# A change to a kernel

A Trainium2 kernel in raw Bass. Each change is traced through the code before it is run; then its result is given, and at the end why.

## The inputs

From the reference program:

~~~python
kernel_name = 'mk_decoder_preln_d1_seqx_r4_06ee3f'
~~~

The reference program's inputs, by name, type and shape:

~~~text
x: float32 [2, 1024, 256]
ctx_1024: float32 [2, 77, 256]
mask_BxS2_ik0: int32 [2, 77]
L0_attn_W_in: float32 [256, 4096]
L0_attn_b_in: float32 [4096]
L0_attn_W_out: float32 [1024, 256]
L0_attn_b_out: float32 [256]
L0_xattn_Wq: float32 [256, 256]
L0_xattn_bq: float32 [256]
L0_xattn_Wk: float32 [256, 256]
L0_xattn_bk: float32 [256]
L0_xattn_Wv: float32 [256, 256]
L0_xattn_bv: float32 [256]
L0_xattn_Wo: float32 [256, 256]
L0_xattn_bo: float32 [256]
L0_ffn_gate_w: float32 [8, 256]
L0_ffn_rms_w: float32 [256]
L0_ffn_W1: float32 [8, 704, 256]
L0_ffn_W2: float32 [8, 704, 256]
L0_ffn_W3: float32 [8, 256, 704]
~~~

## The kernel

This version passes the check below. Parts that the changes do not touch are left out, as marked.

~~~python
from contextlib import ExitStack
import concourse.bass as bass
from concourse import mybir
ALU = mybir.AluOpType
ACT = mybir.ActivationFunctionType
AX = mybir.AxisListType
F32 = mybir.dt.float32
F32R = mybir.dt.float32r
U32 = mybir.dt.uint32
P = 128
B, T, D = 2, 1024, 256
H, DH = 16, 64
DC = D // P
NT = B * T // P
SB = T // P
HALF = T // 2
G = B * H
PAIRS = G // 2
EPS_D, EPS_LN, EPS_RMS = 1e-4, 1e-5, 1e-6
XH, XD = 16, D // 16
KC = 77
HPB = 4
HPC = XH // DC
LOGITS = ((0, 0, 0, 6), (1, 0, 6, 2), (1, 2, 8, 4), (2, 0, 12, 4))
LBANKS = ((0, 0, 6), (1, 6, 6), (2, 12, 4))
E, DE = 8, 704
NC = -(-DE // P)
DEH = DE // 2
ET = 2 * NT + E
NEG = -1e9
C_ID, C_SEL, C_SCALE, C_ONE, C_LO, C_HM, C_IOTA, C_W = 0, 128, 192, 193, 194, 195, 203, 211
R_TRI, R_ONES, R_POS, R_TILE, R_STEP, R_EXCL, R_SIGN, R_TOK = 0, P, 2 * P, 3 * P, 3 * P + ET, 3 * P + ET + NT, 3 * P + ET + NT + 9 * E, 3 * P + ET + NT + 10 * E
R_W = R_TOK + NT
# ... lines 34 to 57 left out
def program(nc, x, ctx_t, mask, w_in, b_in, w_out, w_x, b_cols, rows_in, gate_w, w1, w2, w3, consts, r_consts, out):
    with ExitStack() as ctx:
        def sb(name, shape, dt=F32):
            return ctx.enter_context(nc.sbuf_tensor(name, shape, dt))
        def psum(name, shape, dt=F32):
            return ctx.enter_context(nc.psum_tensor(name, shape, dt))
        def sem(name):
            return ctx.enter_context(nc.semaphore(name))
        ps_s = psum("ps_s", [P, 2, T])
        ps_o = psum("ps_o", [P, T])
        ps_p = psum("ps_p", [P, T])
        h_t = nc.dram_tensor("h_t", [PAIRS, P, T], F32, kind="Internal").ap()
        y_rows = nc.dram_tensor("y_rows", [NT * P, D], F32, kind="Internal").ap()
        o_rows = nc.dram_tensor("o_rows", [ET * P, D], F32, kind="Internal").ap()
        cst = sb("cst", [P, C_W])
        x_sb = sb("x_sb", [P, NT, D])
        xn_t = sb("xn_t", [P, DC, B * T])
# ... lines 75 to 78 left out
        w_head = sb("w_head", [P, 2, DC, 4 * DH])
        b_qk = sb("b_qk", [P, H])
        b_vg = sb("b_vg", [P, H])
        qk = sb("qk", [P, T])
# ... lines 83 to 89 left out
        vg = sb("vg", [P, 2, T])
        v_aug = sb("v_aug", [P, 2, SB, P])
        wts = sb("wts", [P, 2, SB, T])
        rinv = sb("rinv", [P, T])
        g_r = sb("g_r", [P, T])
        h_pair = sb("h_pair", [P, T])
        eps_d = sb("eps_d", [P, 1])
        eps_ln = sb("eps_ln", [P, 1])
        w_o = sb("w_o", [P, H // 2, D])
        w_x_sb = sb("w_x_sb", [P, 4, DC, D])
        ctx_sb = sb("ctx_sb", [P, DC, B * KC])
        b_qk_x = sb("b_qk_x", [P, 2 * DC])
# ... lines 102 to 134 left out
        room = wts[:].rearrange("p a b t -> p (a b t)")
        room_at = [0]
        def take(n):
            room_at[0] += n
            return room[:, room_at[0] - n:room_at[0]]
# ... lines 140 to 142 left out
        w_end = room_at[0]
# ... lines 144 to 146 left out
        h_sb = take(2 * DE).rearrange("p (s n) -> p s n", s=2)
        h_tt = take(2 * NC * P).rearrange("p (s n t) -> p s n t", s=2, n=NC)
        o_sb = take(2 * D).rearrange("p (s d) -> p s d", s=2)
        room_at[0] = w_end
        oh_lo = take(2 * NT * P).rearrange("p (r s) -> p r s", s=P)
        oh_hi = take(2 * NT * ET).rearrange("p (r e) -> p r e", e=ET)
        rc = take(R_W)
# ... lines 154 to 171 left out
        names = ("x_in", "c_in", "stats_ok", "aggr_ok", "std_ok", "rstd_ok", "xn_ok", "tr_ok", "xnt_ok",
                 "w_even", "w_odd", "qk_proj", "vg_proj", "norm_mm", "v_turned", "s_ready", "av_done",
                 "qk_ok", "hi_ok", "vg_ok", "norms_ok", "norms_hi_ok", "split_ok", "v_ok", "max_ok", "h_ok",
                 "sq_ok", "gr_ok", "sqrt_ok", "ln_ok", "w_ok", "rln_ok", "r_ok", "h_out", "eps_ok",
                 "kv_mm", "k_ok", "kv_ok", "mask_ok", "xb_ok",
                 "ht_in", "y_mm", "pt_mm", "xt_mm", "avx_mm", "q_mm", "ot_mm", "lg_mm", "out_mm", "yt_mm", "gl_mm",
                 "x1_ok", "st_ok", "mv_ok", "xn2_ok", "xnt2_ok", "ptd_ok", "den_ok", "o_ok", "qt_ok", "ot_ok", "l_ok",
# ... lines 179 to 185 left out
        S_ = type("Sems", (), s)
# ... lines 187 to 189 left out
        def rs_rows(par):
            return slice(64, 128) if par == 0 else slice(0, 64)
        def v_rows(par):
            return slice(0, 64) if par == 0 else slice(64, 128)
        @block.sync
        def _(sp):
            sp.dma_start(x_sb[:], x.rearrange("b (n p) d -> p (b n) d", p=P)).then_inc(S_.x_in, 16)
            sp.dma_start(cst[:], consts).then_inc(S_.c_in, 16)
            sp.dma_start(b_qk[:], b_in[0]).then_inc(S_.c_in, 16)
            sp.dma_start(b_vg[:], b_in[1]).then_inc(S_.c_in, 16)
            for c in range(DC):
                sp.dma_start(ctx_sb[:, c], ctx_t[c * P:(c + 1) * P]).then_inc(S_.c_in, 16)
            for k in range(4):
                sp.dma_start(w_x_sb[:, k], w_x[k].rearrange("(c p) n -> p c n", p=P)).then_inc(S_.c_in, 16)
            sp.dma_start(b_qk_x[:], b_cols).then_inc(S_.c_in, 16)
            for k in range(4):
                sp.dma_start(brow[:, k], rows_in[k:k + 1].partition_broadcast(P)).then_inc(S_.c_in, 16)
            sp.dma_start(mask_i[:], mask.partition_broadcast(P)).then_inc(S_.c_in, 16)
            sp.dma_start(gate_sb[:], gate_w.rearrange("(c p) e -> p c e", p=P)).then_inc(S_.c_in, 16)
            sp.dma_start(w_o[:], w_out.rearrange("(q p) n -> p q n", p=P)).then_inc(S_.c_in, 16)
            def load_head(col, par):
                src = w_in.rearrange("(c p) n -> p c n", p=P)[:, :, bass.ds(col, 4 * DH)]
                sp.dma_start(w_head[:, par], src).then_inc((S_.w_even, S_.w_odd)[par], 16)
            def store_pair(p):
                sp.wait_ge(S_.x_in, 16)
                sp.wait_ge(S_.h_ok, 2 * p + 2)
                sp.dma_start(h_t[bass.ds(p, 1)].rearrange("a p t -> p (a t)"), h_pair[:]).then_inc(S_.h_out, 16)
            load_head(0, 0)
            load_head(4 * DH, 1)
            for b in range(B):
                p0 = b * H // 2
                with sp.Fori(max(p0, 1), p0 + H // 2) as p:
                    for par in range(2):
                        sp.wait_ge(S_.vg_proj, 2 * p + par - 1)
                        load_head(((p - p0) * 2 + par) * 4 * DH, par)
                    store_pair(p - 1)
            store_pair(PAIRS - 1)
            sp.wait_ge(S_.h_out, 16 * PAIRS)
            def load_tile(i):
                src = h_t.rearrange("(b q) p t -> b p q t", b=B)[bass.ds((i >> 3) & 1, 1), :, :, bass.ds((i & 7) * P, P)]
                sp.dma_start(h_tile, src.rearrange("b p q t -> p (b q) t")).then_inc(S_.ht_in, 16)
            def store_rows(i):
                sp.wait_ge(S_.x_in, 16)
                sp.wait_ge(S_.y_ok, i + 1)
                sp.dma_start(y_rows[bass.ds(i * P, P)], y_n).then_inc(S_.yr_out, 16)
            def load_expert(e, slot):
                for k, w in enumerate((w1, w2)):
                    sp.dma_start(w12[:, slot, k], w[bass.ds(e, 1)].rearrange("e (c p) n -> p (e c) n", p=P)).then_inc(S_.e_in, 16)
                sp.dma_start(w3_sb[:, slot, 0:NC - 1], w3[bass.ds(e, 1), 0:(NC - 1) * P].rearrange(
                    "e (n p) d -> p (e n) d", p=P)).then_inc(S_.e_in, 16)
                sp.dma_start(w3_sb[0:DE - (NC - 1) * P, slot, NC - 1], w3[bass.ds(e, 1), (NC - 1) * P:DE].rearrange(
                    "e p d -> p (e d)")).then_inc(S_.e_in, 16)
            load_tile(0)
            sp.wait_ge(S_.av_done, G)
            sp.dma_start(rc, r_consts).then_inc(S_.rc_in, 16)
            load_expert(0, 0)
            sp.wait_ge(S_.e_in, 64)
# ... lines 247 to 269 left out
            sp.wait_ge(S_.done, 64)
        @block.tensor
        def _(pe):
            pe.wait_ge(S_.c_in, 272)
            for b in range(B):
                for c in range(DC):
                    for cc in range(DC):
# ... lines 277 to 292 left out
                    mm.then_inc(S_.tr_ok, 1)
            pe.wait_ge(S_.xnt_ok, NT // 4 * DC)
            pe.wait_ge(S_.kv_ok, 1)
            def project(g, p, par, first):
                tok = ((p >> 3) & 1) * T
                pe.wait_ge((S_.w_even, S_.w_odd)[par], 16 * (p + 1))
                if not first:
                    pe.wait_ge(S_.v_ok, g)
                for th in range(2):
                    for c in range(DC):
                        mm = pe.matmul(ps_p[:, th * HALF:(th + 1) * HALF], w_head[:, par, c, 0:P],
                                       xn_t[:, c, bass.ds(tok + th * HALF, HALF)], start=c == 0, stop=c == DC - 1)
                mm.then_inc(S_.qk_proj, 1)
                pe.wait_ge(S_.qk_ok, g + 1)
                for th in range(2):
                    for c in range(DC):
                        mm = pe.matmul(ps_p[:, th * HALF:(th + 1) * HALF], w_head[:, par, c, P:2 * P],
                                       xn_t[:, c, bass.ds(tok + th * HALF, HALF)], start=c == 0, stop=c == DC - 1)
                mm.then_inc(S_.vg_proj, 1)
                pe.wait_ge(S_.vg_ok, g + 1)
                pe.wait_ge(S_.sq_ok, g + 1)
                for th in range(2):
                    mm = pe.matmul(ps_p[64:128, th * HALF:(th + 1) * HALF], cst[:, C_SEL:C_SEL + 64],
                                   qk_sq[:, th * HALF:(th + 1) * HALF], start=True, stop=True)
                mm.then_inc(S_.norm_mm, 1)
                pe.wait_ge(S_.c_in, 272)
                pe.wait_ge(S_.norms_ok, g + 1)
                for b in range(SB):
                    mm = pe.transpose(ps_p[:, b * DH:(b + 1) * DH], vg[0:64, par, b * P:(b + 1) * P],
                                      cst[0:64, C_ID:C_ID + 64])
                mm.then_inc(S_.v_turned, 1)
            def distances(g, b, first):
                if b == 0:
                    pe.wait_ge(S_.split_ok, g + 1)
                if not first or b >= 2:
                    pe.wait_ge(S_.max_ok, 8 * g + b - 1)
                for th in range(2):
                    t = slice(th * HALF, (th + 1) * HALF)
                    pe.matmul(ps_s[:, b % 2, t], ka[:, b * P:(b + 1) * P], qa[:, t], start=True, stop=False)
                    mm = pe.matmul(ps_s[:, b % 2, t], kb[:, b * P:(b + 1) * P], qb[:, t], start=False, stop=True)
                mm.then_inc(S_.s_ready, 1)
            def values(g, par, b, first):
                if b == 0:
                    pe.wait_ge(S_.v_ok, g + 1)
                    if not first:
                        pe.wait_ge(S_.h_ok, g)
                if b % 2 == 0:
                    pe.wait_ge(S_.w_ok, 4 * g + b // 2 + 1)
                for th in range(2):
                    t = slice(th * HALF, (th + 1) * HALF)
                    mm = pe.matmul(ps_o[:, t], v_aug[:, par, b, :], wts[:, par, b, t], start=b == 0, stop=b == SB - 1)
                if b == SB - 1:
                    mm.then_inc(S_.av_done, 1)
            def head(g, p, par, n):
                project(g, p, par, n == 0)
                for b in range(SB):
                    distances(g, b, n == 0)
                    if n >= 1:
                        values(g - 1, 1 - par, b, n == 1)
            head(0, 0, 0, 0)
            head(1, 0, 1, 1)
            with pe.Fori(1, PAIRS) as p:
                head(2 * p, p, 0, 2)
                head(2 * p + 1, p, 1, 2)
            for b in range(SB):
                values(G - 1, 1, b, False)
            bank_a, bank_b, bank_x = ps_o[:, 0:512], ps_o[:, 512:1024], ps_s[:, 1, 512:1024]
            def attn_out(i, part, n):
                if part == 0:
                    if n == 0:
                        pe.wait_ge(S_.h_ok, G)
                    else:
                        pe.wait_ge(S_.x1_ok, i)
                    pe.wait_ge(S_.ht_in, 16 * (i + 1))
                for q in range(part * H // 4, (part + 1) * H // 4):
                    mm = pe.matmul(bank_a[:, 0:D], h_tile[:, q, :], w_o[:, q, :], start=q == 0, stop=q == H // 2 - 1)
                if part:
                    mm.then_inc(S_.y_mm, 1)
# ... lines 371 to 379 left out
            def query(i):
                pe.wait_ge(S_.xnt2_ok, i + 1)
                for c in range(DC):
                    for cc in range(DC):
                        mm = pe.matmul(bank_b[:, c * P:(c + 1) * P], w_x_sb[:, 0, cc, c * P:(c + 1) * P], xn2_t[:, cc, :],
                                       start=cc == 0, stop=cc == DC - 1)
                mm.then_inc(S_.q_mm, 1)
# ... lines 387 to 415 left out
            def turn_o(i):
                pe.wait_ge(S_.o_ok, i + 1)
                for c in range(DC):
                    mm = pe.transpose(bank_x[:, c * P:(c + 1) * P], o_x.rearrange("p h d -> p (h d)")[:, c * P:(c + 1) * P], ident)
                mm.then_inc(S_.ot_mm, 1)
            def x_out(i):
                pe.wait_ge(S_.ot_ok, i + 1)
                for c in range(DC):
                    mm = pe.matmul(bank_x[:, 0:D], o_t[:, c, :], w_x_sb[:, 3, c, :], start=c == 0, stop=c == DC - 1)
                mm.then_inc(S_.out_mm, 1)
            def turn_y(i, queries):
                pe.wait_ge(S_.y_ok, i + 1)
                if queries:
                    pe.wait_ge(S_.qt_ok, i + 3)
                for c in range(DC):
                    mm = pe.transpose(bank_b[:, c * P:(c + 1) * P], y_n[:, c * P:(c + 1) * P], ident)
                mm.then_inc(S_.yt_mm, 1)
            def gates(i):
                pe.wait_ge(S_.yt_ok, i + 1)
                for c in range(DC):
                    mm = pe.matmul(bank_b[:, 0:E], y_tile[:, c, :], gate_sb[:, c, :], start=c == 0, stop=c == DC - 1)
                mm.then_inc(S_.gl_mm, 1)
            def step(t, n, s1=True, s2=True, s3=True, s4=True):
                if s3:
                    turn_p(t - 2, 0, n - 2)
                    turn_p(t - 2, 1, n - 2)
                if s2:
                    turn_x(t - 1, n - 1)
                if s3:
                    turn_p(t - 2, 2, n - 2)
                    turn_p(t - 2, 3, n - 2)
                if s2:
                    query(t - 1)
                    logits(t - 1, n - 1)
                if s3:
                    x_values(t - 2, n - 2)
                if s1:
                    attn_out(t, 0, n)
                if s4:
                    turn_y(t - 3, s2)
                if s3:
                    turn_o(t - 2)
                if s1:
                    attn_out(t, 1, n)
                if s4:
                    gates(t - 3)
                if s3:
                    x_out(t - 2)
# ... lines 464 to 496 left out
                                       w12[:, bass.ds(slot, 1), k, c, j * DEH:(j + 1) * DEH], start=c == 0, stop=c == DC - 1)
                mm.then_inc(S_.ug_mm, 1)
            def turn_h(i, par, lead):
                pe.wait_ge(S_.c_in, 272)
                pe.wait_ge(S_.hm_ok, 2 * i + 2)
                for n in range(NC):
                    m = min(P, DE - n * P)
                    if n == 0 and not lead:
                        pe.wait_ge(S_.hta_ok, i)
                    if n == 4 and not lead:
                        pe.wait_ge(S_.htd_ok, i)
                    mm = pe.transpose(ps_p[0:m, n * P:(n + 1) * P], h_sb[:, par, n * P:n * P + m], ident)
                    if n == 3:
                        mm.then_inc(S_.th_a, 1)
                mm.then_inc(S_.th_b, 1)
# ... lines 512 to 521 left out
            def slot_of(i):
                return pe.value_load(tab_i[0:1, bass.ds(ET + i, 1)], min_val=0, max_val=1)
# ... lines 524 to 549 left out
        def _(dve):
# ... lines 551 to 572 left out
                dve.wait_ge(S_.tr_ok, k + 1)
                dve.tensor_copy(xn_t[:, c, n * 512:(n + 1) * 512],
                                ps_s[:, (k % 4) // 2, (k % 2) * 512:(k % 2) * 512 + 512]).then_inc(S_.xnt_ok, 1)
            dve.wait_ge(S_.c_in, 272)
            dve.tensor_scalar(mask_f[:].rearrange("p b k -> p (b k)"), mask_i[:], NEG, None, ALU.mult)
            dve.wait_ge(S_.kv_mm, 1)
            for b in range(B):
# ... lines 580 to 588 left out
                vv = dve.tensor_tensor(v_x[:, b, :, 0:XD], ps_p[0:KC, HALF + b * D:HALF + (b + 1) * D].rearrange("p (h d) -> p h d", d=XD),
                                       brow[0:KC, 1].rearrange("p (h d) -> p h d", d=XD), ALU.add)
            vv.then_inc(S_.kv_ok, 1)
            def prepare(g, p, par, n):
                first = n == 0
                hd = (p & (H // 2 - 1)) * 2 + par
                dve.wait_ge(S_.qk_proj, g + 1)
                if not first:
                    dve.wait_ge(S_.sq_ok, g)
                    dve.wait_ge(S_.s_ready, 8 * g)
                dve.tensor_scalar(qk[:], ps_p[:], b_qk[:, bass.ds(hd, 1)], cst[:, C_SCALE:C_SCALE + 1],
                                  ALU.add, ALU.mult).then_inc(S_.qk_ok, 1)
                dve.wait_ge(S_.qk_ok, g + 1)
                dve.tensor_copy(qa[0:64], qk[0:64])
                dve.tensor_copy(ka[64:128], qk[64:128]).then_inc(S_.hi_ok, 1)
                dve.tensor_copy(qb[0:64], qk[0:64])
                dve.tensor_copy(ka[0:64], qk[64:128])
                dve.wait_ge(S_.hi_ok, g + 1)
                dve.tensor_tensor(qa[64:128], qk[0:64], qa[0:64], ALU.subtract)
                dve.tensor_tensor(kb[0:64], qk[64:128], ka[64:128], ALU.subtract)
                dve.wait_ge(S_.vg_proj, g + 1)
                if n >= 2:
                    dve.wait_ge(S_.gr_ok, g - 1)
                dve.tensor_scalar(vg[:, par], ps_p[:], b_vg[:, bass.ds(hd, 1)], None, ALU.add).then_inc(S_.vg_ok, 1)
                dve.wait_ge(S_.norm_mm, g + 1)
                dve.tensor_scalar(norms[64:128], ps_p[64:128], cst[64:128, C_ONE:C_ONE + 1], None,
                                  ALU.add).then_inc(S_.norms_ok, 1)
                dve.wait_ge(S_.norms_ok, g + 1)
                dve.tensor_copy(norms_hi[64:128], norms[64:128]).then_inc(S_.norms_hi_ok, 1)
                dve.wait_ge(S_.norms_hi_ok, g + 1)
                dve.scalar_tensor_tensor(out=qb[64:96], in0=norms_hi[64:96].bitcast(F32), scalar=cst[64:96, C_LO:C_LO + 1],
                                         in1=norms[64:96], op0=ALU.mult, op1=ALU.add)
                dve.scalar_tensor_tensor(out=kb[64:96], in0=norms_hi[96:128].bitcast(F32), scalar=cst[96:128, C_LO:C_LO + 1],
                                         in1=norms[96:128], op0=ALU.mult, op1=ALU.add).then_inc(S_.split_ok, 1)
                dve.wait_ge(S_.v_turned, g + 1)
                dve.tensor_copy(v_aug[:, par, :, v_rows(par)],
                                ps_p[:, 0:SB * DH].rearrange("p (b d) -> p b d", d=DH)).then_inc(S_.v_ok, 1)
            def guard(g, par, b):
                dve.wait_ge(S_.s_ready, 8 * g + b + 1)
                dve.tensor_scalar(wts[:, par, b, :], ps_s[:, b % 2, :], 0.0, None, ALU.max).then_inc(S_.max_ok, 1)
            def gate(g, p, par, first):
                dve.wait_ge(S_.gr_ok, g + 1)
                if par == 0 and not first:
                    dve.wait_ge(S_.h_out, 16 * p)
                dve.tensor_tensor(h_pair[v_rows(par)], ps_o[v_rows(par)], g_r[64:128], ALU.mult).then_inc(S_.h_ok, 1)
            def head(g, p, par, n):
                prepare(g, p, par, n)
                if n >= 2:
                    gate(g - 2, p - 1, par, False if not isinstance(p, int) else p == 1)
                for b in range(SB):
                    guard(g, par, b)
            head(0, 0, 0, 0)
            head(1, 0, 1, 1)
            head(2, 1, 0, 2)
            head(3, 1, 1, 2)
            with dve.Fori(2, PAIRS) as p:
                head(2 * p, p, 0, 2)
                head(2 * p + 1, p, 1, 2)
            gate(G - 2, PAIRS - 1, 0, False)
            gate(G - 1, PAIRS - 1, 1, False)
            bank_a, bank_b, bank_x = ps_o[:, 0:512], ps_o[:, 512:1024], ps_s[:, 1, 512:1024]
            def xt(i):
                return x_sb[:, bass.ds(i, 1), :].rearrange("p a d -> p (a d)")
            def residual(i, n):
# ... lines 653 to 655 left out
                else:
                    dve.wait_ge(S_.x1b_ok, i)
                dve.tensor_tensor(x1s[:], xt(i), bank_a[:, 0:D], ALU.add).then_inc(S_.x1_ok, 1)
                dve.wait_ge(S_.x1_ok, i + 1)
                dve.bn_stats(st2[:, 0, :], x1s[:]).then_inc(S_.st_ok, 1)
# ... lines 661 to 665 left out
            def norm_x(i, n):
                dve.wait_ge(S_.r1_ok, i + 1)
                dve.wait_ge(S_.mv_ok, i + 1)
                if n >= 1:
                    dve.wait_ge(S_.xt_mm, i)
                dve.tensor_scalar(xn2, x1s[:], mv2[:, 0, 0:1], r2[:, 0:1], ALU.subtract, ALU.mult).then_inc(S_.xn2_ok, 1)
            def copy_xt(i):
                dve.wait_ge(S_.xt_mm, i + 1)
                dve.tensor_copy(xn2_t.rearrange("p c t -> p (c t)"), bank_b[:, 0:D]).then_inc(S_.xnt2_ok, 1)
            def copy_q(i):
                dve.wait_ge(S_.q_mm, i + 1)
                for c in range(DC):
                    q = dve.tensor_scalar(q_t[:, c], bank_b[:, c * P:(c + 1) * P], b_qk_x[:, c:c + 1], XD ** -0.5, ALU.add, ALU.mult)
                q.then_inc(S_.qt_ok, 1)
# ... lines 680 to 694 left out
            def probs_t(i, k, n):
                dve.wait_ge(S_.pt_mm, 4 * i + k + 1)
                if n >= 1:
                    dve.wait_ge(S_.avx_mm, i)
                dve.tensor_copy(p_t[:, HPB * k:HPB * (k + 1), :].rearrange("p h t -> p (h t)"),
                                ps_p[0:KC, HALF:2 * HALF]).then_inc(S_.ptd_ok, 1)
            def divide(i):
                dve.wait_ge(S_.avx_mm, i + 1)
                av = bank_x[:, 0:XH * (XD + 1)].rearrange("p (h d) -> p h d", d=XD + 1)
                dve.reciprocal(den[:], av[:, :, XD]).then_inc(S_.den_ok, 1)
                dve.wait_ge(S_.den_ok, i + 1)
                dve.tensor_tensor(o_x, av[:, :, 0:XD], den[:].unsqueeze(2).broadcast_to([P, XH, XD]), ALU.mult).then_inc(S_.o_ok, 1)
            def copy_o(i):
                dve.wait_ge(S_.ot_mm, i + 1)
                dve.tensor_copy(o_t.rearrange("p c t -> p (c t)"), bank_x[:, 0:D]).then_inc(S_.ot_ok, 1)
# ... lines 710 to 717 left out
            def moments2(i):
                dve.wait_ge(S_.xb_ok, 1)
                dve.wait_ge(S_.st2_ok, i + 1)
                dve.bn_aggr(mv2[:, 1, :], st2[:, 1, :]).then_inc(S_.mv2_ok, 1)
            def norm_x2(i, n):
                dve.wait_ge(S_.r2_ok, i + 1)
                if n >= 1:
                    dve.wait_ge(S_.base_ok, i)
                dve.tensor_scalar(xin, x2s[:], mv2[:, 1, 0:1], r2[:, 1:2], ALU.subtract, ALU.mult).then_inc(S_.xin_ok, 1)
            def expert_in(i, n):
                dve.wait_ge(S_.r3_ok, i + 1)
                if n >= 1:
                    dve.wait_ge(S_.yr_out, 16 * i)
                dve.scalar_tensor_tensor(out=y_n, in0=xin, scalar=r2[:, 2:3], in1=brow[:, 3], op0=ALU.mult,
                                         op1=ALU.mult).then_inc(S_.y_ok, 1)
            def copy_y(i):
                dve.wait_ge(S_.yt_mm, i + 1)
                dve.tensor_copy(y_tile.rearrange("p c t -> p (c t)"), bank_b[:, 0:D]).then_inc(S_.yt_ok, 1)
            def copy_gates(i):
                dve.wait_ge(S_.gl_mm, i + 1)
                dve.tensor_copy(gl[:, bass.ds(i, 1), :].rearrange("p a e -> p (a e)"), bank_b[:, 0:E]).then_inc(S_.gl_ok, 1)
            def step(t, n, s1=True, s2=True, s3=True, s4=True):
                if s3:
                    probs_t(t - 2, 1, n - 2)
                if s2:
                    copy_xt(t - 1)
                if s4:
                    norm_x2(t - 3, n - 3)
                if s3:
                    probs_t(t - 2, 3, n - 2)
                if s2:
                    copy_q(t - 1)
                if s4:
                    expert_in(t - 3, n - 3)
                if s2:
                    mask_max(t - 1, n - 1)
                if s3:
                    divide(t - 2)
                if s4:
                    copy_y(t - 3)
                if s3:
                    copy_o(t - 2)
                if s1:
                    residual(t, n)
                if s4:
                    copy_gates(t - 3)
                if s3:
                    residual2(t - 2, n - 2)
                if s1:
                    norm_x(t, n)
                if s3:
                    moments2(t - 2)
# ... lines 770 to 851 left out
            def copy_in(i, par, n):
                dve.wait_ge(S_.yt2_mm, i + 1)
                if n >= 2:
                    dve.wait_ge(S_.ug_mm, 2 * i - 2)
                dve.tensor_copy(y_tt[:, par].rearrange("p c t -> p (c t)"), ps_o[:, 0:D]).then_inc(S_.ytt_ok, 1)
            def gated(i, par, j, n):
                dve.wait_ge(S_.silu_ok, 2 * i + j + 1)
                if j == 0 and n >= 2:
                    dve.wait_ge(S_.th_b, i - 1)
                t = slice(j * DEH, (j + 1) * DEH)
                dve.tensor_tensor(h_sb[:, par, t], s_up[:, t], ps_s[:, 1, j * HALF:j * HALF + DEH], ALU.mult).then_inc(S_.hm_ok, 1)
# ... lines 863 to 869 left out
            def expert_tile(i, par, n, last=False):
                gated(i, par, 0, n)
                if n >= 1:
                    copy_h(i - 1, 1 - par, n - 1)
                gated(i, par, 1, n)
                if not last:
                    copy_in(i + 1, 1 - par, n + 1)
# ... lines 877 to 889 left out
            for c in range(4):
                dve.wait_ge((S_.og0, S_.og1, S_.og2, S_.og3)[c], 16 * 2 * NT // 4)
                for k in range(2):
                    for i in range(c * NT // 4, (c + 1) * NT // 4):
                        q = dve.scalar_tensor_tensor(out=x_sb[:, i], in0=o_tok[:, k, i], scalar=pw[:, 3 + k, i:i + 1],
                                                     in1=x_sb[:, i], op0=ALU.mult, op1=ALU.add)
                    q.then_inc(S_.sum_ok if k == 0 else S_.acc_ok, 1)
                    if k == 0:
                        dve.wait_ge(S_.sum_ok, c + 1)
        @block.scalar
        def _(act):
            act.wait_ge(S_.eps_ok, 1)
            act.wait_ge(S_.aggr_ok, 1)
            act.activation(std[:], mean_var[:, :, 1], ACT.Sqrt, bias=eps_ln[:, 0:1]).then_inc(S_.std_ok, 1)
            def chunk(par, c):
                return wts[:, par, 2 * c:2 * c + 2, :].rearrange("p b t -> p (b t)")
            def rows(g, par, first):
                act.wait_ge(S_.av_done, g + 1)
                if not first:
                    act.wait_ge(S_.gr_ok, g)
                act.activation(rinv[64:128], ps_o[rs_rows(par)], ACT.Ln, bias=eps_d[rs_rows(par), 0:1]).then_inc(S_.rln_ok, 1)
                act.wait_ge(S_.rln_ok, g + 1)
                act.activation(rinv[64:128], rinv[64:128], ACT.Exp, scale=-1.0).then_inc(S_.r_ok, 1)
            def head(g, par, n):
                for c in range(4):
                    act.wait_ge(S_.max_ok, 8 * g + 2 * c + 2)
                    act.activation(chunk(par, c), chunk(par, c), ACT.Sqrt).then_inc(S_.sqrt_ok, 1)
                act.preload_act_table_set("natural_log_exp_and_others")
                if n >= 1:
                    rows(g - 1, 1 - par, n == 1)
                def ln(c):
                    act.wait_ge(S_.sqrt_ok, 4 * g + c + 1)
                    act.activation(chunk(par, c), chunk(par, c), ACT.Ln, bias=eps_d[:, 0:1]).then_inc(S_.ln_ok, 1)
                def exp(c):
                    act.wait_ge(S_.ln_ok, 4 * g + c + 1)
                    act.activation(chunk(par, c), chunk(par, c), ACT.Exp, scale=-2.0).then_inc(S_.w_ok, 1)
                ln(0)
                for c in range(4):
                    if c < 3:
                        ln(c + 1)
                    exp(c)
            head(0, 0, 0)
            head(1, 1, 1)
            with act.Fori(1, PAIRS) as p:
                head(2 * p, 0, 2)
                head(2 * p + 1, 1, 2)
            rows(G - 1, 1, False)
            def probs_t(i, k, n):
                act.wait_ge(S_.pt_mm, 4 * i + k + 1)
                if n >= 1:
                    act.wait_ge(S_.avx_mm, i)
                act.activation(p_t[:, HPB * k:HPB * (k + 1), :].rearrange("p h t -> p (h t)"), ps_p[0:KC, 0:HALF],
                               ACT.Copy).then_inc(S_.pta_ok, 1)
            def rstd_of(i, src, dst, scale, eps, logged, ready):
                act.activation(dst, src, ACT.Ln, bias=eps[:, 0:1], scale=scale).then_inc(logged, 1)
                act.wait_ge(logged, i + 1)
                act.activation(dst, dst, ACT.Exp, scale=-0.5).then_inc(ready, 1)
            def step(t, n, s1=True, s2=True, s3=True, s4=True):
                if s3:
                    probs_t(t - 2, 0, n - 2)
                if s4:
                    i = t - 3
                    act.wait_ge(S_.mv2_ok, i + 1)
                    if n >= 4:
                        act.wait_ge(S_.xin_ok, i)
                    rstd_of(i, mv2[:, 1, 1:2], r2[:, 1:2], 1.0, eps_ln, S_.lr2, S_.r2_ok)
                if s3:
                    probs_t(t - 2, 2, n - 2)
                if s4:
                    act.wait_ge(S_.xin_ok, i + 1)
                    if n >= 4:
                        act.wait_ge(S_.y_ok, i)
                    act.activation(sq_junk, xin, ACT.Square, accum_out=r2[:, 3:4]).then_inc(S_.ms_ok, 1)
                    act.wait_ge(S_.ms_ok, i + 1)
                    rstd_of(i, r2[:, 3:4], r2[:, 2:3], 1.0 / D, eps_rms, S_.lr3, S_.r3_ok)
                if s2:
                    act.wait_ge(S_.sub_ok, t)
                    act.activation(lg, lg, ACT.Exp).then_inc(S_.exp_ok, 1)
                if s1:
                    act.wait_ge(S_.mv_ok, t + 1)
                    if n >= 1:
                        act.wait_ge(S_.xn2_ok, t)
                    rstd_of(t, mv2[:, 0, 1:2], r2[:, 0:1], 1.0, eps_ln, S_.lr1, S_.r1_ok)
# ... lines 973 to 980 left out
            def silu(i, j, n):
                act.wait_ge(S_.ug_mm, 2 * i + j + 1)
                if n >= 1:
                    act.wait_ge(S_.hm_ok, 2 * i + j - 1)
                act.activation(s_up[:, j * DEH:(j + 1) * DEH], ps_s[:, 0, j * HALF:j * HALF + DEH],
                               ACT.Silu).then_inc(S_.silu_ok, 1)
            def copy_h(i, par, n):
                act.wait_ge(S_.th_a, i + 1)
                if n >= 2:
                    act.wait_ge(S_.w3_mm, i - 1)
                act.activation(h_tt[:, par, 0:4].rearrange("p n t -> p (n t)"), ps_p[:, 0:4 * P], ACT.Copy).then_inc(S_.hta_ok, 1)
            def copy_out(i, par, k, n):
                act.wait_ge(S_.w3_mm, i + 1)
                if n >= 2:
                    act.wait_ge((S_.os_even, S_.os_odd)[par], 16 * k)
                act.activation(o_sb[:, par], ps_o[:, HALF:HALF + D], ACT.Copy).then_inc(S_.o_ok2, 1)
# ... lines 997 to 1013 left out
        def _(pool):
            def squares(g, first, gated=True):
                pool.wait_ge(S_.qk_ok, g + 1)
                if not first:
                    pool.wait_ge(S_.norm_mm, g)
                if gated:
                    pool.wait_ge(S_.gr_ok, g - 2)
                pool.tensor_tensor(qk_sq[:], qk[:], qk[:], ALU.mult).then_inc(S_.sq_ok, 1)
            def gate_rows(g, par, first, after):
                pool.wait_ge(S_.r_ok, g + 1)
                pool.wait_ge(S_.sq_ok, after)
                if not first:
                    pool.wait_ge(S_.h_ok, g)
                pool.tensor_tensor(g_r[64:128], vg[64:128, par], rinv[64:128], ALU.mult).then_inc(S_.gr_ok, 1)
            pool.wait_ge(S_.xn_ok, 1)
            pool.wait_ge(S_.c_in, 272)
            pool.tensor_tensor(x_sb[:], x_sb[:], brow[:, 0:1].broadcast_to([P, NT, D]), ALU.add).then_inc(S_.xb_ok, 1)
            squares(0, True, gated=False)
            squares(1, False, gated=False)
            squares(2, False, gated=False)
            gate_rows(0, 0, True, 3)
            squares(3, False)
            gate_rows(1, 1, False, 4)
            with pool.Fori(2, PAIRS) as p:
                for par in range(2):
                    squares(2 * p + par, False)
                    gate_rows(2 * p + par - 2, par, False, 2 * p + par + 1)
            gate_rows(G - 2, 0, False, G)
            gate_rows(G - 1, 1, False, G)
            def step(t, s1=True, s2=True, s4=True):
                if s4:
                    i = t - 3
                    x2 = x_sb[:, bass.ds(i, 1), :].rearrange("p a d -> p (a d)")
                    pool.wait_ge(S_.xin_ok, i + 1)
                    pool.tensor_tensor(x2, x2s[:], xin, ALU.add).then_inc(S_.base_ok, 1)
                if s2:
                    pool.wait_ge(S_.lmax_ok, t)
                    pool.tensor_tensor(lg, lg, lmax[:].unsqueeze(2).broadcast_to([P, XH, KC]), ALU.subtract).then_inc(S_.sub_ok, 1)
                if s1:
                    x1 = x_sb[:, bass.ds(t, 1), :].rearrange("p a d -> p (a d)")
                    pool.wait_ge(S_.xn2_ok, t + 1)
                    pool.tensor_tensor(x1, x1s[:], brow[:, 2], ALU.add).then_inc(S_.x1b_ok, 1)
# ... lines 1056 to 1074 left out
            def store(k, par):
                i = 2 * k + par
                pool.wait_ge(S_.tab_ok, 1)
                pool.wait_ge(S_.o_ok2, i + 1)
                pool.dma_start(o_rows[bass.ds(i * P, P)], o_sb[:, par]).then_inc((S_.os_even, S_.os_odd)[par], 16)
# ... lines 1080 to 1096 left out
def kernel(x, ctx_1024, mask_BxS2_ik0, L0_attn_W_in, L0_attn_b_in, L0_attn_W_out, L0_attn_b_out,
# ... lines 1098 to 1122 left out
    args = [nc.dram_tensor(f"in_{n}", v.shape, mybir.dt.from_np(v.dtype), kind="ExternalInput").ap() for n, v in laid_out.items()]
    out = nc.dram_tensor("out_y", (B, T, D), F32, kind="ExternalOutput").ap()
# ... lines 1125 to 1128 left out
~~~

## The check

Each version is built for the chip and then run in the instruction-level simulator with its race detector on. The run must end, and the outputs must be finite and agree with the reference within bounds. A version can fail by a data race, a semaphore race, a deadlock, NaN or inf, wrong values, a read of memory that it has not written, or a refusal by the build. The simulator fills memory that was never written with NaN and refuses most reads of bytes that still belong to an earlier tile.

## Change 1, to the kernel above

~~~diff
--- before.py
+++ after.py
@@ -90,12 +90,12 @@
         vg = sb("vg", [P, 2, T])
         v_aug = sb("v_aug", [P, 2, SB, P])
         wts = sb("wts", [P, 2, SB, T])
+        o_raw = sb("o_raw", [P, T])
         rinv = sb("rinv", [P, T])
         g_r = sb("g_r", [P, T])
         h_pair = sb("h_pair", [P, T])
         eps_d = sb("eps_d", [P, 1])
         eps_ln = sb("eps_ln", [P, 1])
-        w_o = sb("w_o", [P, H // 2, D])
         w_x_sb = sb("w_x_sb", [P, 4, DC, D])
         ctx_sb = sb("ctx_sb", [P, DC, B * KC])
         b_qk_x = sb("b_qk_x", [P, 2 * DC])
@@ -147,6 +147,7 @@
         h_sb = take(2 * DE).rearrange("p (s n) -> p s n", s=2)
         h_tt = take(2 * NC * P).rearrange("p (s n t) -> p s n t", s=2, n=NC)
         o_sb = take(2 * D).rearrange("p (s d) -> p s d", s=2)
+        w_o = room[:, w_end:w_end + H // 2 * D].rearrange("p (q n) -> p q n", n=D)
         room_at[0] = w_end
         oh_lo = take(2 * NT * P).rearrange("p (r s) -> p r s", s=P)
         oh_hi = take(2 * NT * ET).rearrange("p (r e) -> p r e", e=ET)
@@ -172,7 +173,7 @@
         names = ("x_in", "c_in", "stats_ok", "aggr_ok", "std_ok", "rstd_ok", "xn_ok", "tr_ok", "xnt_ok",
                  "w_even", "w_odd", "qk_proj", "vg_proj", "norm_mm", "v_turned", "s_ready", "av_done",
                  "qk_ok", "hi_ok", "vg_ok", "norms_ok", "norms_hi_ok", "split_ok", "v_ok", "max_ok", "h_ok",
-                 "sq_ok", "gr_ok", "sqrt_ok", "ln_ok", "w_ok", "rln_ok", "r_ok", "h_out", "eps_ok",
+                 "sq_ok", "gr_ok", "sqrt_ok", "ln_ok", "w_ok", "rln_ok", "r_ok", "h_out", "eps_ok", "oraw_ok", "wo_in",
                  "kv_mm", "k_ok", "kv_ok", "mask_ok", "xb_ok",
                  "ht_in", "y_mm", "pt_mm", "xt_mm", "avx_mm", "q_mm", "ot_mm", "lg_mm", "out_mm", "yt_mm", "gl_mm",
                  "x1_ok", "st_ok", "mv_ok", "xn2_ok", "xnt2_ok", "ptd_ok", "den_ok", "o_ok", "qt_ok", "ot_ok", "l_ok",
@@ -206,7 +207,6 @@
                 sp.dma_start(brow[:, k], rows_in[k:k + 1].partition_broadcast(P)).then_inc(S_.c_in, 16)
             sp.dma_start(mask_i[:], mask.partition_broadcast(P)).then_inc(S_.c_in, 16)
             sp.dma_start(gate_sb[:], gate_w.rearrange("(c p) e -> p c e", p=P)).then_inc(S_.c_in, 16)
-            sp.dma_start(w_o[:], w_out.rearrange("(q p) n -> p q n", p=P)).then_inc(S_.c_in, 16)
             def load_head(col, par):
                 src = w_in.rearrange("(c p) n -> p c n", p=P)[:, :, bass.ds(col, 4 * DH)]
                 sp.dma_start(w_head[:, par], src).then_inc((S_.w_even, S_.w_odd)[par], 16)
@@ -223,6 +223,8 @@
                         sp.wait_ge(S_.vg_proj, 2 * p + par - 1)
                         load_head(((p - p0) * 2 + par) * 4 * DH, par)
                     store_pair(p - 1)
+            sp.wait_ge(S_.av_done, G)
+            sp.dma_start(w_o, w_out.rearrange("(q p) n -> p q n", p=P)).then_inc(S_.wo_in, 16)
             store_pair(PAIRS - 1)
             sp.wait_ge(S_.h_out, 16 * PAIRS)
             def load_tile(i):
@@ -240,7 +242,6 @@
                 sp.dma_start(w3_sb[0:DE - (NC - 1) * P, slot, NC - 1], w3[bass.ds(e, 1), (NC - 1) * P:DE].rearrange(
                     "e p d -> p (e d)")).then_inc(S_.e_in, 16)
             load_tile(0)
-            sp.wait_ge(S_.av_done, G)
             sp.dma_start(rc, r_consts).then_inc(S_.rc_in, 16)
             load_expert(0, 0)
             sp.wait_ge(S_.e_in, 64)
@@ -270,7 +271,7 @@
             sp.wait_ge(S_.done, 64)
         @block.tensor
         def _(pe):
-            pe.wait_ge(S_.c_in, 272)
+            pe.wait_ge(S_.c_in, 256)
             for b in range(B):
                 for c in range(DC):
                     for cc in range(DC):
@@ -293,30 +294,31 @@
                     mm.then_inc(S_.tr_ok, 1)
             pe.wait_ge(S_.xnt_ok, NT // 4 * DC)
             pe.wait_ge(S_.kv_ok, 1)
-            def project(g, p, par, first):
+            def project(g, p, par, k):
                 tok = ((p >> 3) & 1) * T
+                for th in range(2):
+                    for c in range(DC):
+                        mm = pe.matmul(ps_p[:, th * HALF:(th + 1) * HALF], w_head[:, par, c, k * P:(k + 1) * P],
+                                       xn_t[:, c, bass.ds(tok + th * HALF, HALF)], start=c == 0, stop=c == DC - 1)
+                mm.then_inc((S_.qk_proj, S_.vg_proj)[k], 1)
+            def project_qk(g, p, par, first):
                 pe.wait_ge((S_.w_even, S_.w_odd)[par], 16 * (p + 1))
                 if not first:
                     pe.wait_ge(S_.v_ok, g)
-                for th in range(2):
-                    for c in range(DC):
-                        mm = pe.matmul(ps_p[:, th * HALF:(th + 1) * HALF], w_head[:, par, c, 0:P],
-                                       xn_t[:, c, bass.ds(tok + th * HALF, HALF)], start=c == 0, stop=c == DC - 1)
-                mm.then_inc(S_.qk_proj, 1)
+                project(g, p, par, 0)
+            def square_norms(g):
                 pe.wait_ge(S_.qk_ok, g + 1)
-                for th in range(2):
-                    for c in range(DC):
-                        mm = pe.matmul(ps_p[:, th * HALF:(th + 1) * HALF], w_head[:, par, c, P:2 * P],
-                                       xn_t[:, c, bass.ds(tok + th * HALF, HALF)], start=c == 0, stop=c == DC - 1)
-                mm.then_inc(S_.vg_proj, 1)
-                pe.wait_ge(S_.vg_ok, g + 1)
                 pe.wait_ge(S_.sq_ok, g + 1)
                 for th in range(2):
                     mm = pe.matmul(ps_p[64:128, th * HALF:(th + 1) * HALF], cst[:, C_SEL:C_SEL + 64],
                                    qk_sq[:, th * HALF:(th + 1) * HALF], start=True, stop=True)
                 mm.then_inc(S_.norm_mm, 1)
-                pe.wait_ge(S_.c_in, 272)
+            def project_vg(g, p, par):
                 pe.wait_ge(S_.norms_ok, g + 1)
+                project(g, p, par, 1)
+            def turn_v(g, par):
+                pe.wait_ge(S_.c_in, 256)
+                pe.wait_ge(S_.vg_ok, g + 1)
                 for b in range(SB):
                     mm = pe.transpose(ps_p[:, b * DH:(b + 1) * DH], vg[0:64, par, b * P:(b + 1) * P],
                                       cst[0:64, C_ID:C_ID + 64])
@@ -335,7 +337,7 @@
                 if b == 0:
                     pe.wait_ge(S_.v_ok, g + 1)
                     if not first:
-                        pe.wait_ge(S_.h_ok, g)
+                        pe.wait_ge(S_.oraw_ok, g)
                 if b % 2 == 0:
                     pe.wait_ge(S_.w_ok, 4 * g + b // 2 + 1)
                 for th in range(2):
@@ -343,24 +345,40 @@
                     mm = pe.matmul(ps_o[:, t], v_aug[:, par, b, :], wts[:, par, b, t], start=b == 0, stop=b == SB - 1)
                 if b == SB - 1:
                     mm.then_inc(S_.av_done, 1)
-            def head(g, p, par, n):
-                project(g, p, par, n == 0)
-                for b in range(SB):
+            def head(g, p, par, n, last=False):
+                distances(g, 0, n == 0)
+                distances(g, 1, n == 0)
+                project_vg(g, p, par)
+                for b in range(2, SB):
                     distances(g, b, n == 0)
+                    if b == SB - 2 and not last:
+                        project_qk(g + 1, p + par, 1 - par, False)
                     if n >= 1:
-                        values(g - 1, 1 - par, b, n == 1)
+                        values(g - 1, 1 - par, b - 2, n == 1)
+                    if b == 5:
+                        turn_v(g, par)
+                if not last:
+                    square_norms(g + 1)
+                if n >= 1:
+                    values(g - 1, 1 - par, SB - 2, False)
+                    values(g - 1, 1 - par, SB - 1, False)
+            project_qk(0, 0, 0, True)
+            square_norms(0)
             head(0, 0, 0, 0)
             head(1, 0, 1, 1)
-            with pe.Fori(1, PAIRS) as p:
+            with pe.Fori(1, PAIRS - 1) as p:
                 head(2 * p, p, 0, 2)
                 head(2 * p + 1, p, 1, 2)
+            head(G - 2, PAIRS - 1, 0, 2)
+            head(G - 1, PAIRS - 1, 1, 2, last=True)
             for b in range(SB):
                 values(G - 1, 1, b, False)
             bank_a, bank_b, bank_x = ps_o[:, 0:512], ps_o[:, 512:1024], ps_s[:, 1, 512:1024]
             def attn_out(i, part, n):
                 if part == 0:
                     if n == 0:
-                        pe.wait_ge(S_.h_ok, G)
+                        pe.wait_ge(S_.oraw_ok, G)
+                        pe.wait_ge(S_.wo_in, 16)
                     else:
                         pe.wait_ge(S_.x1_ok, i)
                     pe.wait_ge(S_.ht_in, 16 * (i + 1))
@@ -497,7 +515,7 @@
                                        w12[:, bass.ds(slot, 1), k, c, j * DEH:(j + 1) * DEH], start=c == 0, stop=c == DC - 1)
                 mm.then_inc(S_.ug_mm, 1)
             def turn_h(i, par, lead):
-                pe.wait_ge(S_.c_in, 272)
+                pe.wait_ge(S_.c_in, 256)
                 pe.wait_ge(S_.hm_ok, 2 * i + 2)
                 for n in range(NC):
                     m = min(P, DE - n * P)
@@ -573,7 +591,7 @@
                 dve.wait_ge(S_.tr_ok, k + 1)
                 dve.tensor_copy(xn_t[:, c, n * 512:(n + 1) * 512],
                                 ps_s[:, (k % 4) // 2, (k % 2) * 512:(k % 2) * 512 + 512]).then_inc(S_.xnt_ok, 1)
-            dve.wait_ge(S_.c_in, 272)
+            dve.wait_ge(S_.c_in, 256)
             dve.tensor_scalar(mask_f[:].rearrange("p b k -> p (b k)"), mask_i[:], NEG, None, ALU.mult)
             dve.wait_ge(S_.kv_mm, 1)
             for b in range(B):
@@ -589,15 +607,17 @@
                 vv = dve.tensor_tensor(v_x[:, b, :, 0:XD], ps_p[0:KC, HALF + b * D:HALF + (b + 1) * D].rearrange("p (h d) -> p h d", d=XD),
                                        brow[0:KC, 1].rearrange("p (h d) -> p h d", d=XD), ALU.add)
             vv.then_inc(S_.kv_ok, 1)
-            def prepare(g, p, par, n):
-                first = n == 0
-                hd = (p & (H // 2 - 1)) * 2 + par
+            def head_of(p, par):
+                return (p & (H // 2 - 1)) * 2 + par
+            def copy_qk(g, p, par, first):
                 dve.wait_ge(S_.qk_proj, g + 1)
                 if not first:
                     dve.wait_ge(S_.sq_ok, g)
+                dve.tensor_scalar(qk[:], ps_p[:], b_qk[:, bass.ds(head_of(p, par), 1)], cst[:, C_SCALE:C_SCALE + 1],
+                                  ALU.add, ALU.mult).then_inc(S_.qk_ok, 1)
+            def split(g, first):
+                if not first:
                     dve.wait_ge(S_.s_ready, 8 * g)
-                dve.tensor_scalar(qk[:], ps_p[:], b_qk[:, bass.ds(hd, 1)], cst[:, C_SCALE:C_SCALE + 1],
-                                  ALU.add, ALU.mult).then_inc(S_.qk_ok, 1)
                 dve.wait_ge(S_.qk_ok, g + 1)
                 dve.tensor_copy(qa[0:64], qk[0:64])
                 dve.tensor_copy(ka[64:128], qk[64:128]).then_inc(S_.hi_ok, 1)
@@ -606,10 +626,7 @@
                 dve.wait_ge(S_.hi_ok, g + 1)
                 dve.tensor_tensor(qa[64:128], qk[0:64], qa[0:64], ALU.subtract)
                 dve.tensor_tensor(kb[0:64], qk[64:128], ka[64:128], ALU.subtract)
-                dve.wait_ge(S_.vg_proj, g + 1)
-                if n >= 2:
-                    dve.wait_ge(S_.gr_ok, g - 1)
-                dve.tensor_scalar(vg[:, par], ps_p[:], b_vg[:, bass.ds(hd, 1)], None, ALU.add).then_inc(S_.vg_ok, 1)
+            def split_norms(g):
                 dve.wait_ge(S_.norm_mm, g + 1)
                 dve.tensor_scalar(norms[64:128], ps_p[64:128], cst[64:128, C_ONE:C_ONE + 1], None,
                                   ALU.add).then_inc(S_.norms_ok, 1)
@@ -620,9 +637,18 @@
                                          in1=norms[64:96], op0=ALU.mult, op1=ALU.add)
                 dve.scalar_tensor_tensor(out=kb[64:96], in0=norms_hi[96:128].bitcast(F32), scalar=cst[96:128, C_LO:C_LO + 1],
                                          in1=norms[96:128], op0=ALU.mult, op1=ALU.add).then_inc(S_.split_ok, 1)
+            def copy_vg(g, p, par, n):
+                dve.wait_ge(S_.vg_proj, g + 1)
+                if n >= 2:
+                    dve.wait_ge(S_.gr_ok, g - 1)
+                dve.tensor_scalar(vg[:, par], ps_p[:], b_vg[:, bass.ds(head_of(p, par), 1)], None, ALU.add).then_inc(S_.vg_ok, 1)
+            def copy_v(g, par):
                 dve.wait_ge(S_.v_turned, g + 1)
                 dve.tensor_copy(v_aug[:, par, :, v_rows(par)],
                                 ps_p[:, 0:SB * DH].rearrange("p (b d) -> p b d", d=DH)).then_inc(S_.v_ok, 1)
+            def copy_values(g):
+                dve.wait_ge(S_.av_done, g + 1)
+                dve.tensor_copy(o_raw[:], ps_o[:]).then_inc(S_.oraw_ok, 1)
             def guard(g, par, b):
                 dve.wait_ge(S_.s_ready, 8 * g + b + 1)
                 dve.tensor_scalar(wts[:, par, b, :], ps_s[:, b % 2, :], 0.0, None, ALU.max).then_inc(S_.max_ok, 1)
@@ -630,22 +656,39 @@
                 dve.wait_ge(S_.gr_ok, g + 1)
                 if par == 0 and not first:
                     dve.wait_ge(S_.h_out, 16 * p)
-                dve.tensor_tensor(h_pair[v_rows(par)], ps_o[v_rows(par)], g_r[64:128], ALU.mult).then_inc(S_.h_ok, 1)
-            def head(g, p, par, n):
-                prepare(g, p, par, n)
+                dve.tensor_tensor(h_pair[v_rows(par)], o_raw[v_rows(par)], g_r[64:128], ALU.mult).then_inc(S_.h_ok, 1)
+            def head(g, p, par, n, last=False):
                 if n >= 2:
-                    gate(g - 2, p - 1, par, False if not isinstance(p, int) else p == 1)
+                    copy_values(g - 2)
                 for b in range(SB):
                     guard(g, par, b)
+                    if b == 4:
+                        copy_vg(g, p, par, n)
+                        if n >= 2:
+                            gate(g - 2, p - 1, par, False if not isinstance(p, int) else p == 1)
+                    if b == 5:
+                        copy_v(g, par)
+                    if b == SB - 2 and not last:
+                        copy_qk(g + 1, p + par, 1 - par, False)
+                if not last:
+                    split(g + 1, False)
+                    split_norms(g + 1)
+            copy_qk(0, 0, 0, True)
+            split(0, True)
+            split_norms(0)
             head(0, 0, 0, 0)
             head(1, 0, 1, 1)
             head(2, 1, 0, 2)
             head(3, 1, 1, 2)
-            with dve.Fori(2, PAIRS) as p:
+            with dve.Fori(2, PAIRS - 1) as p:
                 head(2 * p, p, 0, 2)
                 head(2 * p + 1, p, 1, 2)
-            gate(G - 2, PAIRS - 1, 0, False)
-            gate(G - 1, PAIRS - 1, 1, False)
+            head(G - 2, PAIRS - 1, 0, 2)
+            head(G - 1, PAIRS - 1, 1, 2, last=True)
+            for par in range(2):
+                dve.wait_ge(S_.h_ok, G - 2 + par)
+                copy_values(G - 2 + par)
+                gate(G - 2 + par, PAIRS - 1, par, False)
             bank_a, bank_b, bank_x = ps_o[:, 0:512], ps_o[:, 512:1024], ps_s[:, 1, 512:1024]
             def xt(i):
                 return x_sb[:, bass.ds(i, 1), :].rearrange("p a d -> p (a d)")
@@ -904,10 +947,10 @@
             def chunk(par, c):
                 return wts[:, par, 2 * c:2 * c + 2, :].rearrange("p b t -> p (b t)")
             def rows(g, par, first):
-                act.wait_ge(S_.av_done, g + 1)
+                act.wait_ge(S_.oraw_ok, g + 1)
                 if not first:
                     act.wait_ge(S_.gr_ok, g)
-                act.activation(rinv[64:128], ps_o[rs_rows(par)], ACT.Ln, bias=eps_d[rs_rows(par), 0:1]).then_inc(S_.rln_ok, 1)
+                act.activation(rinv[64:128], o_raw[rs_rows(par)], ACT.Ln, bias=eps_d[rs_rows(par), 0:1]).then_inc(S_.rln_ok, 1)
                 act.wait_ge(S_.rln_ok, g + 1)
                 act.activation(rinv[64:128], rinv[64:128], ACT.Exp, scale=-1.0).then_inc(S_.r_ok, 1)
             def head(g, par, n):
@@ -915,8 +958,6 @@
                     act.wait_ge(S_.max_ok, 8 * g + 2 * c + 2)
                     act.activation(chunk(par, c), chunk(par, c), ACT.Sqrt).then_inc(S_.sqrt_ok, 1)
                 act.preload_act_table_set("natural_log_exp_and_others")
-                if n >= 1:
-                    rows(g - 1, 1 - par, n == 1)
                 def ln(c):
                     act.wait_ge(S_.sqrt_ok, 4 * g + c + 1)
                     act.activation(chunk(par, c), chunk(par, c), ACT.Ln, bias=eps_d[:, 0:1]).then_inc(S_.ln_ok, 1)
@@ -927,7 +968,11 @@
                 for c in range(4):
                     if c < 3:
                         ln(c + 1)
+                    if n >= 1 and c == 3:
+                        rows(g - 1, 1 - par, n == 1)
                     exp(c)
+                if n >= 1 and 3 == 4:
+                    rows(g - 1, 1 - par, n == 1)
             head(0, 0, 0)
             head(1, 1, 1)
             with act.Fori(1, PAIRS) as p:
@@ -1026,7 +1071,7 @@
                     pool.wait_ge(S_.h_ok, g)
                 pool.tensor_tensor(g_r[64:128], vg[64:128, par], rinv[64:128], ALU.mult).then_inc(S_.gr_ok, 1)
             pool.wait_ge(S_.xn_ok, 1)
-            pool.wait_ge(S_.c_in, 272)
+            pool.wait_ge(S_.c_in, 256)
             pool.tensor_tensor(x_sb[:], x_sb[:], brow[:, 0:1].broadcast_to([P, NT, D]), ALU.add).then_inc(S_.xb_ok, 1)
             squares(0, True, gated=False)
             squares(1, False, gated=False)
@@ -1034,11 +1079,15 @@
             gate_rows(0, 0, True, 3)
             squares(3, False)
             gate_rows(1, 1, False, 4)
-            with pool.Fori(2, PAIRS) as p:
+            squares(4, False)
+            with pool.Fori(2, PAIRS - 1) as p:
                 for par in range(2):
-                    squares(2 * p + par, False)
                     gate_rows(2 * p + par - 2, par, False, 2 * p + par + 1)
-            gate_rows(G - 2, 0, False, G)
+                    squares(2 * p + par + 1, False)
+            gate_rows(G - 4, 0, False, G - 1)
+            squares(G - 1, False)
+            for par in range(2):
+                gate_rows(G - 3 + par, 1 - par, False, G)
             gate_rows(G - 1, 1, False, G)
             def step(t, s1=True, s2=True, s4=True):
                 if s4:
~~~

### Trace

1. Hunks in order.
 - Allocation: `o_raw` [P, T] F32 is added (4 KiB per partition). `w_o` (8 KiB) stops being a buffer of its own and becomes a view of `room` (the `wts` bytes) from `w_end`, 2048 floats long.
 - Semaphores: `oraw_ok` and `wo_in` are added.
 - SP: the `w_o` load moves out of the `c_in` group to after `av_done >= G`. The later `av_done` wait is removed.
 - `c_in` waits: 272 becomes 256 on PE, DVE and Pool.
 - PE: `project` is split into `project_qk`, `square_norms`, `project_vg` and `turn_v`. These interleave with distances, and the values lag two blocks. `values` and `attn_out` wait on `oraw_ok` in place of `h_ok`.
 - DVE: `prepare` is split up, `copy_values` copies `ps_o` to `o_raw`, and `gate` reads `o_raw`.
 - ACT: `rows` reads `o_raw` and moves to just before `exp(3)`.
 - Pool: in the loop `squares(g+1)` now follows `gate_rows(g-2)`.

2. Does 256 match the loads? The remaining `c_in` DMAs are `cst`, `b_qk`, `b_vg` (3), `ctx_sb` (2), `w_x_sb` (4), `b_qk_x` (1), `brow` (4), `mask_i` (1) and `gate_sb` (1). That is 16 loads, and 16 × 16 = 256. Every printed 272 is changed.

3. Does the moved `w_o` collide? `oh_lo` takes 2·16·128 = 4096 floats from `w_end`, so `w_o` lies inside it. `rc` begins 4096 + 1280 floats past `w_end`, and the expert weights end at `w_end`. The load follows `sp.wait_ge(S_.av_done, G)`, after which PE has finished reading `wts`; ACT finished earlier, since each `values` pair waits on `w_ok`. The reader waits `wo_in` 16. Lines 144 to 146, 154 to 171 and router_constants are not shown, so other users of that range cannot be checked. SBUF shrinks by 4 KiB.

4. PE against DVE, a middle head g.
 - PE issues distances 0 and 1, then `project_vg` (waits `norms_ok` g+1). It continues with distances 2 to 5 and values 0 to 3 of g-1, then `turn_v` (waits `vg_ok` g+1).
 - DVE issues `copy_values(g-2)`, guards 0 to 4, `copy_vg`, `gate(g-2)`, guard 5, then `copy_v`.
 - Guard 5 needs distances 5, which PE issues before `turn_v`. `copy_v` needs `turn_v`, which needs only `copy_vg`.
 - PE distances 6 needs `max_ok` 8g+5 (guard 4). `project_qk(g+1)` needs `v_ok` g+1, and guard 6 needs only distances 6. `copy_qk(g+1)` then follows `qk_proj` g+2.
 - Distances 7 needs `max_ok` 8g+6, which is guard 5.
 No cycle appears here.

5. ACT and Pool in that head. `rows(g-2)` sits before `exp(3)` of head g-1 and needs `oraw_ok` g-1, from the start of DVE head g. That start needs `av_done` g-1 (end of PE head g-1) and `norm_mm` g+1, which PE issues before values 6 and 7 of g-2. Those values need `exp(3)` of head g-2, already released one head earlier. Pool then runs `gate_rows(g-2)` and `squares(g+1)`, which `square_norms(g+1)` awaits. First trip: `squares(2)` is ungated, so DVE head 2 can start. Last trip: `gate_rows(G-4, ..., G-1)` sees `sq_ok` = G-1, from squares 0 to G-2. Counts agree.

6. Does `ps_p` get overwritten early? `project_qk` follows `v_ok`, `square_norms` follows `qk_ok`, `project_vg` follows `norms_ok`, and `turn_v` follows `vg_ok`. Each previous DVE read is closed by its own wait. For `ps_o`, `values(g-1)` waits `oraw_ok` g-1, so `copy_values(g-2)` has finished. ACT no longer reads `ps_o` in `rows`.

7. Can `o_raw` be overwritten while ACT still reads it? `gate(g-3)` waited `gr_ok`, hence `r_ok`, hence the end of `rows(g-3)`. Between that gate and `copy_values(g-2)` stand guard 5, PE and `av_done`. The tail has `dve.wait_ge(S_.h_ok, G - 2 + par)`.

8. SP weights: pair p+1's even load comes after `store_pair(p-1)`, which waits `h_ok` 2p, the gate of head 2p-1 inside DVE head 2p+1 after guard 4. PE needs that load only in `project_qk` at b = 6 of the same head, and that gate does not depend on it. This order is satisfiable.

9. Operand legality of the changed reads. `rows` takes one tensor, `o_raw[rs_rows(par)]`, with its bias on the same partitions. `copy_values` has one PSUM input and an SBUF output. The gate is now `dve.tensor_tensor(h_pair[v_rows(par)], o_raw[v_rows(par)], g_r[64:128], ALU.mult)`. Where do the inputs start? `v_rows(0)` is `slice(0, 64)`, so at par 0 `in0` starts at partition 0 and `in1` at partition 64. Before the change, `in0` was `ps_o`, in PSUM, so only one SBUF input existed. Now both are SBUF, in quadrants 0 and 2.

10. What follows from that? The Trainium skill's VectorE page says the compiler back end compares the start partitions of the SBUF inputs of `tensor_tensor` and refuses the instruction when they differ, with NCC_IBIR297. It also says that such an instruction can hang the chip together with a later Vector instruction. The kernel's other printed two-input DVE ops keep equal starts, among them `qk[0:64]` with `qa[0:64]`, `qk[64:128]` with `ka[64:128]`, and `norms_hi[96:128]` with `cst[96:128]` and `norms[96:128]`. At par 1 the gate has 64 and 64, which is legal. The par 0 gate is emitted in `head(2, 1, 0, 2)`, in the loop and in the tail, so no schedule avoids it.

11. Weighing. The synchronization traced above closes on the printed lines. The certain fault is the par 0 gate, whose two SBUF inputs start at partitions 0 and 64. It is met at build time, before any run. The remaining doubts are whether the build used here applies that operand rule, and the unseen users of the `w_o` range. The forecast is a refusal by the build.

Verdict before the run: the build refuses it (chance of passing: 9 in 100).

### Result

The version passed the check.

## Why change 1 passed

A near version failed with a data race:

~~~text
RaceCondition: Single-core race (core 0)
WRITE(o_raw) without proper synchronization with prior op READ(o_raw) which is DVE instruction #807, but this WRITE is only synchronized with DVE instructions through #806.
Prior Instruction I-3088 : DVE TensorTensor wait:S[h_out]>=240 out=[dt.float32@h_pair_set:[[1024, 64], [1, 1024]]] in=[dt.float32@o_raw_set:[[1024, 64], [1, 1024]], dt.float32@g_r_set+65536:[[1024, 64], [1, 1024]]] op=AluOpType.mult  update:S[h_ok]++1
Current Instruction I-3090 : DVE TensorCopy wait:S[av_done]>=32 out=[dt.float32@o_raw_set:[[1024, 128], [1, 1024]]] in=[dt.float32@ps_o_set:[[1024, 128], [1, 1024]]]  update:S[oraw_ok]++1
~~~

From that version to this one:

~~~diff
--- before.py
+++ after.py
@@ -687,4 +687,5 @@
             head(G - 1, PAIRS - 1, 1, 2, last=True)
             for par in range(2):
+                dve.wait_ge(S_.h_ok, G - 2 + par)
                 copy_values(G - 2 + par)
                 gate(G - 2 + par, PAIRS - 1, par, False)
~~~

The fragile place is the reuse of the single `o_raw` in the tail, where `copy_values(31)` overwrites what `gate(30)` reads and no guard lies between them.

Inside the heads the order comes through PE. `gate(g-2)` is issued at `b == 4` of head g and guard 5 follows it. PE's distances 7 waits `max_ok` 8g+6, which is guard 5. The last block of `values(g-1)` and its `av_done` come later, so the next `copy_values` is ordered after that gate.

In the tail `values(31)` waits `oraw_ok` 31, from `copy_values(30)`, which precedes `gate(30)`; its `v_ok` and `w_ok` waits do not depend on that gate either. So `av_done` 32 says nothing about that gate. The near run reports this: I-3088 waits `h_out>=240` (16·15, the par 0 gate) and reads `o_raw`; I-3090 waits `av_done>=32` and writes it, synchronized only through #806 while the gate is #807. The differing line `dve.wait_ge(S_.h_ok, G - 2 + par)` waits for 31 at par 1, the count that gate(30) produces. At par 0 it waits for 30, already ordered through PE.

The deciding rule comes from the message: an earlier read on the same DVE queue must be covered by a wait or an explicit drain before its bytes are rewritten. What the unprotected pair would do on a chip was not run.

The trace in hindsight. Step 11 went wrong: "The forecast is a refusal by the build." Step 9 read the starts correctly: `o_raw[0:64]` and `g_r[64:128]` are SBUF inputs at partitions 0 and 64. Step 11 named as a doubt whether this check's build applies NCC_IBIR297, yet called the fault certain and forecast as if it did. The Trainium skill's VectorE page gives that refusal to the compiler back end; the build here accepted the operands, so this check did not enforce that refusal, and the pass settles nothing for the chip.

Step 10 cited the hang without applying its condition. That needs a later instruction, with no wait on the gate and no held instruction between, whose read through the second SBUF interface shares quadrant 2 or 3 with `g_r[64:128]`. In the heads guard 5, `copy_v` and guard 6 read only PSUM, and `copy_qk` then waits `qk_proj`, which PE produces only after the `v_ok` of that `copy_v`. In the tail the `h_ok` wait follows the gate.

Step 7 asked about ACT's read, yet named the guard 5 path and quoted the tail wait. It never worked out why `av_done` 32 alone leaves gate(30) open. Step 3's "the expert weights end at `w_end`" rests on lines left out.

To carry over. When a matmul result is copied from PSUM into one reused SBUF buffer, check each peeled tail trip for the order between the last read and the next copy, since the in-loop path through another engine may be gone there. A back-end operand refusal stated by a skill page should be kept apart from what this check's build is shown to refuse.
